# A change to a kernel

A Trainium2 kernel in raw Bass. Each change is traced through the code before it is run; then its result is given, and at the end why.

## The inputs

From the reference program:

~~~python
kernel_name = 'mk_conv_preact_d2_conv_nhwc384_r4_81de7d'
_drawn_inputs = setup_inputs
def setup_inputs(seed: int=0):
    np.random.seed(seed)
    _w = jnp.asarray
    def _rec_inputs():
        import jax
        import jax.numpy as jnp
        _gk = jax.random.key(seed)
        x = -0.0001476 + 0.9999 * jax.random.normal(jax.random.fold_in(_gk, 1), (32, 56, 56, 96), jnp.float32)
        return x
    x = _rec_inputs()
    def _L0_conv_setup():
        import jax, jax.numpy as jnp
        import numpy as np
        B, H, W, C = (32, 56, 56, 96)
        HEADS, K, PAD, STRIDE = (12, 3, 1, 2)
        KK = K * K
        key = jax.random.key(seed)
        ks = jax.random.split(key, 5)
        x = jax.random.normal(ks[0], (B, H, W, C), jnp.float32)
        W_v = jax.random.normal(ks[1], (C, C), jnp.float32) / np.float32(np.sqrt(C))
        W_a = jax.random.normal(ks[2], (C, KK * KK * HEADS), jnp.float32) / np.float32(np.sqrt(C))
        b_a = jnp.zeros((KK * KK * HEADS,), jnp.float32)
        W_o = jax.random.normal(ks[3], (C, C), jnp.float32) / np.float32(np.sqrt(C))
        b_o = jnp.zeros((C,), jnp.float32)
        return {'x': x, 'W_v': W_v, 'W_a': W_a, 'b_a': b_a, 'W_o': W_o, 'b_o': b_o}
    _L0_conv_all = _L0_conv_setup()
    _L0_conv_in = {k: v for k, v in _L0_conv_all.items() if k in ('W_v', 'W_a', 'b_a', 'W_o', 'b_o')}
    del _L0_conv_all
    def _L1_conv_setup():
        import jax, jax.numpy as jnp
        import numpy as np
        from jax import lax
        key = jax.random.key(seed)
        k1, k2 = jax.random.split(key)
        x = jax.random.normal(k1, (16, 28, 28, 96), dtype=jnp.float32)
        w = jax.random.normal(k2, (3, 3, 96, 1), dtype=jnp.float32)
        return {'x': x, 'w': w}
    _L1_conv_all = _L1_conv_setup()
    _L1_conv_in = {k: v for k, v in _L1_conv_all.items() if k in ('w',)}
    del _L1_conv_all
    return {'x': x, 'L0_conv_W_v': _L0_conv_in['W_v'], 'L0_conv_W_a': _L0_conv_in['W_a'], 'L0_conv_b_a': _L0_conv_in['b_a'], 'L0_conv_W_o': _L0_conv_in['W_o'], 'L0_conv_b_o': _L0_conv_in['b_o'], 'L1_conv_w': _L1_conv_in['w']}
def setup_inputs(seed=0):
    import zlib
    import numpy as np
    out = dict(_drawn_inputs(seed))
    spreads = {'L0_conv_b_a': (0.0, 0.58), 'L0_conv_b_o': (0.0, 0.1)}
    factors = {}
    for name, (base, spread) in spreads.items():
        noise = np.random.default_rng([zlib.crc32(name.encode()), seed]).standard_normal(out[name].shape)
        drawn = base * np.exp(spread * noise) if base else spread * noise
        out[name] = jnp.asarray(drawn.astype(out[name].dtype))
    for name, factor in factors.items():
        out[name] = (out[name] * factor).astype(out[name].dtype)
    return out
~~~

## The kernel

This version passes the check below. Parts that the changes do not touch are left out, as marked.

~~~python
import concourse.bass as bass
from concourse import mybir
from contextlib import ExitStack
BATCH, SIDE, CH = 32, 56, 96
HEADS, DIM, TAPS = 12, 8, 3
GROUP = 3
WIN = SIDE // 2
GRID = WIN + 1
PIX = SIDE * SIDE
PAD_P = SIDE + 2
PAD_V = SIDE + 3
TP, TT = 112, PIX // 112
HALF = WIN // 2
UNIT = HALF * WIN
ROWS = (HALF + 1, HALF)
PIX0 = (0, SIDE // 2 - 1)
PIXN = (SIDE // 2 + 2, SIDE // 2 + 1)
V_ROWS = 2 * (HALF - 1) + 5
KK = TAPS * TAPS
QN = KK * HEADS
PN = TAPS * HEADS
CHUNK = 448
SCALE = float(DIM) ** -0.5
AXIS = {
    0: [(0, [(0, 1, 0)]), (1, [(0, 1, 1)]), (2, [(0, 1, 2)])],
    1: [(0, [(0, 2, 0)]), (1, [(0, 2, 1)]), (2, [(0, 2, 2), (1, 0, 0)]), (3, [(1, 0, 1)]), (4, [(1, 0, 2)])],
}
CLASSES = [(1, 1), (1, 0), (0, 1), (0, 0)]
# ... lines 29 to 56 stand in the diff
        def sb(name, shape, dt=F32):
            return ctx.enter_context(nc.sbuf_tensor(name, shape, dt))
        def sem(name):
# ... lines 60 to 66 stand in the diff
        ba = sb("ba", [QN, KK])
        bo = sb("bo", [CH, 1])
        wc = sb("wc", [CH, KK])
        sg = sb("sg", [CH, KK])
        sg2 = sb("sg2", [CH, KK])
        half_neg = sb("half_neg", [CH, 1])
        eps = sb("eps", [CH, 1])
        tok_in = sb("tok_in", [TP, TT, CH])
        tok_out = sb("tok_out", [TP, TT, CH])
        X0 = sb("X0", [CH, PIX])
        XN = sb("XN", [CH, PIXN[0], SIDE])
        X1 = sb("X1", [CH, SIDE, SIDE])
        ACC = sb("ACC", [CH, SIDE, SIDE])
        XP = sb("XP", [CH, PAD_P, PAD_P])
# ... lines 81 to 90 stand in the diff
        nmean = sb("nmean", [CH, 2])
        dev = sb("dev", [CH, 2])
        dev2 = sb("dev2", [CH, 2])
        gvar = sb("gvar", [CH, 2])
        gve = sb("gve", [CH, 2])
        rstd = sb("rstd", [CH, 2])
        shift = sb("shift", [CH, 2])
        bc = [ctx.enter_context(nc.psum_tensor(f"bc{b}", [128, 2, 512], F32)) for b in range(2)]
        acc = [ctx.enter_context(nc.psum_tensor(f"acc{b}", [128, 512], F32)) for b in range(2)]
        side = [ctx.enter_context(nc.psum_tensor(f"side{b}", [128, 512], F32)) for b in range(2)]
        weights_in = sem("weights_in")
        weights_up = sem("weights_up")
        pads_zero = sem("pads_zero")
        bcast_full = sem("bcast_full")
        prod_ready = sem("prod_ready")
        summed = sem("summed")
        y_added = sem("y_added")
        side_full = sem("side_full")
        side_read = sem("side_read")
        xn_ready = sem("xn_ready")
# ... lines 111 to 121 stand in the diff
        acc_init = sem("acc_init")
        x1_init = sem("x1_init")
        xp_ready = sem("xp_ready")
        tapped = sem("tapped")
# ... lines 126 to 143 stand in the diff
            if kind == V and which == 1:
                return s2
            if kind == OUT or (kind in (GA, GB) and which == 2):
                return cv
            return s1
        def until(eng, sm, value):
            if not isinstance(value, int) or value > 0:
                eng.wait_ge(sm, value)
        def skip(eng, sm, n=1):
            eng.drain().then_inc(sm, n)
# ... lines 154 to 156 left out
            with eng.Fori(1, BATCH - 1) as i:
                body(i, True, True, True)
            body(BATCH - 1, False, True, True)
            body(BATCH, False, False, True)
        block = ctx.enter_context(nc.Block())
        @block.sync
        def _(sp):
            for dst, src in ((idn[:, :], ident), (grp[:, :], group), (wv[:, :], W_v), (wo[:, :], W_o),
# ... lines 165 to 171 stand in the diff
            sp.dma_start(wc[:, :], w_conv).then_inc(weights_in, 16)
# ... lines 173 to 180 stand in the diff
            def body(i, s1, s2, cv):
                if s1:
                    until(sp, side_full, use_done(i - 1, IN, 0, 6))
                    sp.dma_start(tok_in[:, :, :], x_v[i + 1]).then_inc(x_in, 16)
                if s2:
                    restack(i, 1)
                if s1:
                    restack(i, 0)
                if cv:
                    until(sp, side_read, use_done(i, OUT, 0, 6))
                    sp.dma_start(out_v[i - 1], tok_out[:, :, :]).then_inc(y_out, 16)
            steps(sp, body)
            sp.wait_ge(y_out, 16 * (BATCH + 1))
        @block.gpsimd
        def _(pool):
            nc.gpsimd.memset(half_neg[:, :], -0.5).then_inc(pads_zero, 1)
            nc.gpsimd.memset(eps[:, :], 1e-5).then_inc(pads_zero, 1)
            nc.gpsimd.memset(XP[:, :, :], 0.0).then_inc(pads_zero, 1)
# ... lines 199 to 205 stand in the diff
                n = 0 if h == 0 else 2
                until(pool, xn_ready, upto(2, i, h + 1))
                until(pool, pool_step, upto(4, i, n))
                r0 = 2 * (HALF if h else 0) - PIX0[h]
                nr = 2 * ROWS[h]
                xv = XN[:, r0:r0 + nr, :].rearrange("c r (w two) -> c r w two", two=2)
                nc.gpsimd.tensor_tensor(pc[:, 0:nr, :], xv[:, :, :, 0], xv[:, :, :, 1],
                                        ALU.add).then_inc(pool_step, 1)
                until(pool, pool_step, upto(4, i, n + 1))
                until(pool, side_full, use_done(i, LOG, 0, KK - 1) if h else use_done(i - 1, LOG, 1, KK - 1))
# ... lines 216 to 228 stand in the diff
                until(pool, side_read, use_done(i, GB, 2 if g else 1, 0))
                nc.gpsimd.tensor_tensor(gve[:, c], eps[:, :], gvar[:, c], ALU.subtract).then_inc(gn_scale, 1)
                until(pool, gn_scale, upto(6, i, n + 1))
                nc.gpsimd.tensor_tensor(rstd[:, c], gve[:, c], half_neg[:, :], ALU.pow).then_inc(gn_scale, 1)
# ... lines 233 to 254 stand in the diff
            act.wait_ge(weights_in, 16 * N_W)
            act.wait_ge(pads_zero, N_PADS)
            def read_use(i, n, kind, which, k):
                bank = side[n % 2]
                until(act, side_full, upto(N_USES, i, n + 1))
                if kind == V:
                    h = which
                    r0, r1 = V_CUTS[h][k], V_CUTS[h][k + 1]
                    if k == 0:
                        until(act, prod_ready, upto(BODY, i, 0 if h else SLOTS))
                    top_row = 1 - h
                    ins = nc.scalar.activation(
                        VAL[h][:, top_row + r0:top_row + r1, 1:1 + SIDE],
# ... lines 268 to 276 stand in the diff
                        until(act, x1_init, upto(1, i, 1))
                    ins = nc.scalar.activation(X0t[:, 4 * k:4 * k + 4, :],
                                               bank[0:CH, 0:4 * TP].rearrange("c (t p) -> c t p", t=4), ACT.Identity)
                elif kind == OUT:
                    if k == 0:
                        act.wait_ge(y_out, 16 * i)
                    ins = nc.scalar.activation(tok_out[:, 4 * k:4 * k + 4, :],
                                               bank[0:TP, 0:4 * CH].rearrange("p (t c) -> p t c", t=4), ACT.Identity)
                else:
                    g = which - 1
# ... lines 287 to 309 stand in the diff
                until(act, pool_step, upto(4, i, 2 * h))
                until(act, side_read, use_done(i, V, 1 - h, 3))
                rows = slice(PIX0[h], PIX0[h] + PIXN[h])
                nc.scalar.activation(XN[:, 0:PIXN[h], :], X0i[:, rows, :], ACT.Identity,
                                     bias=shift[:, 0:1], scale=rstd[:, 0:1]).then_inc(xn_ready, 1)
            def start_acc(i):
                until(act, y_added, upto(8, i, 0))
                nc.scalar.activation(ACC[:, :, :], X1[:, :, :], ACT.Identity).then_inc(acc_init, 1)
            def start_x1(i):
                until(act, acc_init, upto(1, i, 1))
                until(act, side_read, use_done(i - 1, IN, 0, 6))
                nc.scalar.activation(X1[:, :, :], X0i, ACT.Identity, bias=bo[:, 0:1]).then_inc(x1_init, 1)
            def rimmed(i):
                until(act, gn_scale, upto(6, i, 3))
# ... lines 324 to 332 stand in the diff
                            if use_on(kind, which, s1, s2, cv):
# ... lines 334 to 353 stand in the diff
            dve.wait_ge(weights_in, 16 * N_W)
# ... lines 355 to 361 stand in the diff
            nc.vector.tensor_scalar(sg2[:, :], wc[:, :], 0.0, None, ALU.is_lt).then_inc(weights_up, 1)
            dve.wait_ge(weights_up, 5)
            nc.vector.tensor_tensor(sg[:, :], sg[:, :], sg2[:, :], ALU.subtract).then_inc(weights_up, 1)
            dve.wait_ge(weights_up, 6)
            nc.vector.tensor_tensor(sg[:, :], sg[:, :], wc[:, :], ALU.subtract).then_inc(weights_up, 1)
            dve.wait_ge(weights_up, 7)
            nc.vector.tensor_tensor(sg[:, :], sg[:, :], wc[:, :], ALU.add).then_inc(weights_up, 1)
            dve.wait_ge(weights_up, 8)
            dve.wait_ge(pads_zero, N_PADS)
            def product(i, g):
                h, s = divmod(g, SLOTS)
                if s == 0:
                    until(dve, side_read, use_done(i, V, 1, 3) if h else use_done(i - 1, V, 0, 3))
                (_, r0, c0, _), (_, r1, c1, _) = TERMS[2 * s:2 * s + 2]
                v0 = VAL[h][:, r0:r0 + 2 * HALF - 1:2, c0:c0 + 2 * WIN - 1:2]
                v = bass.AP(v0.tensor, v0.offset, [v0.ap[0], [(r1 - r0) * PAD_V + c1 - c0, 2], *v0.ap[1:]])
                until(dve, bcast_full, upto(BODY, i, g + 1))
                until(dve, summed, upto(BODY, i, g + 1 - PRODUCTS))
                b = bc[g % 2][0:CH, :, 0:UNIT].rearrange("c a (i j) -> c a i j", j=WIN)
                nc.vector.tensor_tensor(prod[:, g % PRODUCTS, :, :].rearrange("c a (i j) -> c a i j", j=WIN),
                                        b, v, ALU.mult).then_inc(prod_ready, 1)
            def add_class(i, h, c):
                until(dve, summed, upto(BODY, i, h * SLOTS + LAST[c] + 1))
                if h == 0 and c == 0:
                    until(dve, x1_init, upto(1, i, 1))
                pr, pq = CLASSES[c]
                r0 = 2 * HALF * h + pr
# ... lines 389 to 493 stand in the diff
            pe.wait_ge(weights_in, 16 * N_W)
            pe.wait_ge(weights_up, 2)
            pe.wait_ge(pads_zero, N_PADS)
            def fill_use(i, n, kind, which, k):
                bank = side[n % 2]
                until(pe, side_read, upto(N_USES, i, n - 1))
                if kind == V:
                    h = which
                    r0, r1 = V_CUTS[h][k], V_CUTS[h][k + 1]
                    if k == 0:
                        until(pe, xn_ready, upto(2, i, 0) if h else upto(2, i, 1))
                    last = nc.tensor.matmul(bank[0:CH, 0:(r1 - r0) * SIDE], wv[:, :], XN[:, r0:r1, :],
                                            start=True, stop=True)
                elif kind == LOG:
                    h = which
                    if k == 0:
                        until(pe, pool_step, upto(4, i, 2 * h + 2))
                    last = nc.tensor.matmul(bank[0:QN, 0:ROWS[h] * WIN], wa[:, k, :, :],
                                            pooled[:, 0:ROWS[h], :], start=True, stop=True)
                elif kind == IN:
                    if k == 0:
                        until(pe, x_in, 16 * (i + 2))
                    for t in range(4):
# ... lines 517 to 536 stand in the diff
                    for n, ((si, qi, ki), (sj, qj, kj)) in enumerate(who):
                        last = nc.tensor.matmul(
                            bc[g % 2][0:CH, a, 0:UNIT], sel[:, qj, :],
                            stack[h][:, qi, ki * TAPS + kj, si:si + HALF, sj:sj + WIN],
                            start=(n == 0), stop=(n == len(who) - 1))
# ... lines 542 to 556 stand in the diff
                    h, s = divmod(g, SLOTS)
                    if s2:
                        broadcast(i, g)
                        if g >= LAG:
                            add_up(i, g - LAG)
                    elif s1 and s == 0:
                        skip(pe, bcast_full, SLOTS)
                        skip(pe, summed, SLOTS)
                    if g < LAG and cv:
                        add_up(i - 1, BODY + g - LAG)
                    for n, (at, kind, which, k) in enumerate(USES):
                        if at == g:
                            if use_on(kind, which, s1, s2, cv):
                                fill_use(i, n, kind, which, k)
                            else:
                                skip(pe, side_full)
            steps(pe, body)
_INS = ["x", "L0_conv_W_v", "L0_conv_W_a", "L0_conv_b_a", "L0_conv_W_o", "L0_conv_b_o", "L1_conv_w"]
def kernel(**inputs):
    import numpy as np
    from concourse import bacc
    from concourse.bass_utils import run_bass_kernel_spmd
# ... lines 579 to 587 stand in the diff
        arrays["in_" + name] = np.ascontiguousarray(inputs[name])
    arrays["in_L1_conv_w"] = np.ascontiguousarray(np.asarray(inputs["L1_conv_w"]).reshape(KK, CH).T)
    arrays["ident"], arrays["group"], arrays["select"] = ident, group, select
    for name, a in arrays.items():
        args.append(nc.dram_tensor(name, a.shape, mybir.dt.from_np(a.dtype), kind="ExternalInput").ap())
    args.append(nc.dram_tensor("out", (BATCH, SIDE, SIDE, CH), mybir.dt.float32, kind="ExternalOutput").ap())
    build_program(nc, *args)
    r = run_bass_kernel_spmd(nc, [arrays], core_ids=[0])
    return r.results[0]["out"]
~~~

## The check

Each version is built for the chip and then run in the instruction-level simulator with its race detector on. The run must end, and the outputs must be finite and agree with the reference within bounds. A version can fail by a data race, a semaphore race, a deadlock, NaN or inf, wrong values, a read of memory that it has not written, or a refusal by the build. The simulator fills memory that was never written with NaN and refuses most reads of bytes that still belong to an earlier tile.

## Change 1, to the kernel above

~~~diff
--- before.py
+++ after.py
@@ -29,28 +29,46 @@
 TERMS = [(c, rv, cv, [(r, q) for r in rows for q in cols])
          for c, (pr, pc) in enumerate(CLASSES) for rv, rows in AXIS[pr] for cv, cols in AXIS[pc]]
 SLOTS = len(TERMS) // 2
+NOT_PRE = (0, 4, 14, 24, 30, 31)
 LAST = [max(n for n, t in enumerate(TERMS) if t[0] == c) // 2 for c in range(4)]
 BODY = 2 * SLOTS
-LAG = 2
+LAG = 3
 PRODUCTS = 4
 V_CUTS = ((0, 8, 16, 23, 30), (0, 8, 15, 22, 29))
+PARTS = 2
+PART_UP = 4096.0
+PRE = [s for s in range(SLOTS) if TERMS[2 * s][0] == TERMS[2 * s + 1][0] and s not in NOT_PRE]
 V, LOG, IN, OUT, GA, GB = "values", "logits", "in", "out", "mean", "var"
 USES = sorted(
-    [(0 + k, V, 1, k) for k in range(4)] + [(8, GA, 2, 0), (10, GB, 2, 0)]
-    + [(7 + k, IN, 0, k) for k in range(7)] + [(16, GA, 1, 0), (17, GB, 1, 0)]
-    + [(22 + k, LOG, 0, k) for k in range(KK)]
+    [(0 + k, V, 1, k) for k in range(4)] + [(9, GA, 2, 0), (11, GB, 2, 0)]
+    + [(7 + k, IN, 0, k) for k in range(7)] + [(17, GA, 1, 0), (18, GB, 1, 0)]
+    + [(23 + k, LOG, 0, k) for k in range(KK)]
     + [(SLOTS + k, V, 0, k) for k in range(4)]
-    + [(52 + k // 2, OUT, 0, k) for k in range(7)]
-    + [(SLOTS + 22 + k, LOG, 1, k) for k in range(KK)], key=lambda u: u[0])
+    + [(57 + k, OUT, 0, k) for k in range(7)]
+    + [(SLOTS + 23 + k, LOG, 1, k) for k in range(KK)], key=lambda u: u[0])
 N_USES = len(USES)
 assert N_USES % 2 == 0
+MAX, SUB, SUM, INV = "max", "subtract", "sum", "invert"
+SOFT = sorted([(base + at, what, h, n) for base, h in ((0, 1), (SLOTS, 0)) for what, ats in (
+    (MAX, (0, 1, 2, 3)), (SUB, (4, 5, 6)), (SUM, (8, 9, 10, 11)), (INV, (10, 11, 12, 13)))
+    for n, at in enumerate(ats)], key=lambda p: p[0])
+MUL, LOW = "multiply", "low"
+FINE = [(MUL, 0), (MUL, 1), (MUL, 2), (MUL, 3), (MUL, 4), (MUL, 5), (LOW, 0), (LOW, 1), (LOW, 2),
+        (MUL, 6), (MUL, 7), (MUL, 8), (LOW, 3), (LOW, 4), (LOW, 5), (LOW, 6), (LOW, 7), (LOW, 8)]
+FINE_AT = [14 + n * 13 // 18 for n in range(18)]
+def soft_no(what, h, n):
+    return next(m for m, p in enumerate(SOFT) if p[1:] == (what, h, n)) + 1
+def pre_no(g):
+    h, s = divmod(g, SLOTS)
+    return h * len(PRE) + PRE.index(s) + 1
 def use_no(kind, which, k):
     return next(n for n, u in enumerate(USES) if u[1:] == (kind, which, k))
-TAP_SLOTS = [11, 12, 18, 19, 24, 25, 27, 28, 35, 36, 40, 41, 43, 44, 46, 47, 49, 50]
+TAP_SLOTS = sorted(list(range(13, 32)) + [34, 38, 42, 45] + list(range(46, 57)) + [50, 54])
+assert len(TAP_SLOTS) == 36
 def upto(per_body, i, n):
     return (i + 1) * per_body + n
 def build_program(nc, x, W_v, W_a, b_a, W_o, b_o, w_conv, ident, group, select, out):
-    F32, BF16 = mybir.dt.float32, mybir.dt.bfloat16
+    F32, F16 = mybir.dt.float32, mybir.dt.float16
     ALU, ACT, AX = mybir.AluOpType, mybir.ActivationFunctionType, mybir.AxisListType
     ctx = ExitStack()
     with ctx:
@@ -60,7 +78,7 @@
             return ctx.enter_context(nc.semaphore(name))
         idn = sb("idn", [TP, TP])
         grp = sb("grp", [CH, CH])
-        sel = sb("sel", [3 * PN, TAPS, CH], BF16)
+        sel = sb("sel", [PARTS * PN, TAPS, CH], F16)
         wv = sb("wv", [CH, CH])
         wo = sb("wo", [CH, CH])
         wa = sb("wa", [CH, KK, KK, HEADS])
@@ -81,10 +99,10 @@
         VAL = [sb(f"VAL{h}", [CH, V_ROWS, PAD_V]) for h in range(2)]
         pc = sb("pc", [CH, PIXN[0], WIN])
         pooled = sb("pooled", [CH, ROWS[0], WIN])
-        att = sb("att", [QN, KK * ROWS[0] * WIN])
+        att = sb("att", [QN, KK, ROWS[0] * WIN])
         top = sb("top", [QN, ROWS[0] * WIN])
-        parts = [sb(f"part{p}", [QN, KK, ROWS[0], GRID], BF16) for p in range(3)]
-        stack = [sb(f"stack{h}", [3 * PN, TAPS, KK, HALF + 1, GRID], BF16) for h in range(2)]
+        parts = [sb(f"part{p}", [QN, KK, ROWS[0], GRID], F16) for p in range(PARTS)]
+        stack = [sb(f"stack{h}", [PARTS * PN, TAPS, KK, HALF + 1, GRID], F16) for h in range(2)]
         prod = sb("prod", [CH, PRODUCTS, 2, UNIT])
         stats = sb("stats", [CH, 2, 7, 6])
         mv = sb("mv", [CH, 2, 2])
@@ -111,11 +129,13 @@
         pool_step = sem("pool_step")
         soft_step = sem("soft_step")
         exp_done = sem("exp_done")
+        inv_up = sem("inv_up")
+        scaled = sem("scaled")
         hi_done = sem("hi_done")
-        rest_done = sem("rest_done")
-        mid_done = sem("mid_done")
         lo_done = sem("lo_done")
+        pre_added = sem("pre_added")
         stacked = [sem(f"stacked{h}") for h in range(2)]
+        gn_chunk = sem("gn_chunk")
         gn_stat = sem("gn_stat")
         gn_dev = sem("gn_dev")
         gn_scale = sem("gn_scale")
@@ -126,18 +146,19 @@
         x_in = sem("x_in")
         y_out = sem("y_out")
         N_W = 8 + KK
-        N_PADS = 10
+        N_PADS = 9
         x_v = x.rearrange("b h w c -> b (h w) c").rearrange("b (p t) c -> b p t c", t=TT)
         out_v = out.rearrange("b h w c -> b (h w) c").rearrange("b (p t) c -> b p t c", t=TT)
-        soft_order = ["sub1", "sum1", "inv1", "mul1", "max0", "sub0", "sum0", "inv0", "mul0", "max1"]
         X0t = X0[:, :].rearrange("c (p t) -> c t p", t=TT)
         ACCf = ACC[:, :, :].rearrange("c h w -> c (h w)")
         ACCt = ACCf.rearrange("c (p t) -> c t p", t=TT)
         X0i = X0[:, :].rearrange("c (h w) -> c h w", w=SIDE)
         def a4(h):
-            return att[:, 0:KK * ROWS[h] * WIN].rearrange("r (k i j) -> r k i j", k=KK, j=WIN)
-        def soft(i, name):
-            return upto(10, i, soft_order.index(name) + 1)
+            return att[:, :, 0:ROWS[h] * WIN].rearrange("r k (i j) -> r k i j", j=WIN)
+        def soft_done(i, what, h, n):
+            return upto(len(SOFT), i, soft_no(what, h, n))
+        def turn(h):
+            return 0 if h else 1
         def use_done(i, kind, which, k):
             return upto(N_USES, i, use_no(kind, which, k) + 1)
         def use_on(kind, which, s1, s2, cv):
@@ -165,7 +186,7 @@
                              (bo[:, :], b_o.rearrange("(c o) -> c o", o=1)),
                              (tok_out[0:CH, 0:11, :].rearrange("c a b -> c (a b)")[:, 0:KK * QN], W_a)):
                 sp.dma_start(dst, src).then_inc(weights_in, 16)
-            sp.dma_start(tok_in[0:3 * PN, 0:TAPS, :], select).then_inc(weights_in, 16)
+            sp.dma_start(tok_in[0:PARTS * PN, 0:TAPS, :], select).then_inc(weights_in, 16)
             ba_v = b_a.rearrange("(n q k) -> q n k", n=HEADS, q=KK)
             for q in range(KK):
                 sp.dma_start(ba[q * HEADS:(q + 1) * HEADS, :], ba_v[q]).then_inc(weights_in, 16)
@@ -173,8 +194,8 @@
             sp.sem_inc(y_out, 16)
             sp.wait_ge(weights_up, 2)
             def restack(i, h):
-                for p, ready in enumerate((hi_done, mid_done, lo_done)):
-                    until(sp, ready, upto(2, i, 1 if h else 2))
+                for p, (ready, n) in enumerate(((hi_done, 3), (lo_done, KK))):
+                    until(sp, ready, upto(2 * n, i, n * (turn(h) + 1)))
                     for q in range(TAPS):
                         sp.dma_start(stack[h][p * PN:(p + 1) * PN, q, :, 0:ROWS[h], :],
                                      parts[p][q * PN:(q + 1) * PN, :, 0:ROWS[h], :]).then_inc(stacked[h], 16)
@@ -199,7 +220,7 @@
             for h in range(2):
                 nc.gpsimd.memset(VAL[h][:, :, :], 0.0).then_inc(pads_zero, 1)
                 nc.gpsimd.memset(stack[h][:, :, :, :, :], 0.0).then_inc(pads_zero, 1)
-            for p in range(3):
+            for p in range(PARTS):
                 nc.gpsimd.memset(parts[p][:, :, :, :], 0.0).then_inc(pads_zero, 1)
             pool.wait_ge(pads_zero, N_PADS)
             def pooling(i, h):
@@ -216,13 +237,23 @@
                 pv = pc[:, 0:nr, :].rearrange("c (r two) w -> c r two w", two=2)
                 nc.gpsimd.tensor_tensor(pooled[:, 0:ROWS[h], :], pv[:, :, 0, :], pv[:, :, 1, :],
                                         ALU.add).then_inc(pool_step, 1)
-            def split(i, h, first):
-                n = 1 if first else 2
-                av, hi, mid, lo = a4(h), *(p[:, :, 0:ROWS[h], 0:WIN] for p in parts)
-                until(pool, hi_done, upto(2, i, n))
-                nc.gpsimd.tensor_tensor(av, av, hi, ALU.subtract).then_inc(rest_done, 1)
-                until(pool, mid_done, upto(2, i, n))
-                nc.gpsimd.tensor_tensor(lo, av, mid, ALU.subtract).then_inc(lo_done, 1)
+            def fine(i, h, what, k):
+                n = ROWS[h] * WIN
+                m = KK * turn(h)
+                if what == MUL:
+                    until(pool, inv_up, upto(2, i, turn(h) + 1))
+                    a = att[:, k, 0:n]
+                    nc.gpsimd.tensor_tensor(a, a, top[:, 0:n], ALU.mult).then_inc(scaled, 1)
+                else:
+                    until(pool, hi_done, upto(6, i, 3 * turn(h) + k // 3 + 1))
+                    if k == 0:
+                        until(pool, stacked[1 - h], 96 * (i + 1))
+                    nc.gpsimd.tensor_tensor(parts[1][:, k, 0:ROWS[h], 0:WIN], a4(h)[:, k], parts[0][:, k, 0:ROWS[h], 0:WIN],
+                                            ALU.subtract).then_inc(lo_done, 1)
+            def pre_add(i, g):
+                until(pool, prod_ready, upto(BODY, i, g + 1))
+                p = prod[:, g % PRODUCTS, :, :]
+                nc.gpsimd.tensor_tensor(p[:, 0, :], p[:, 0, :], p[:, 1, :], ALU.add).then_inc(pre_added, 1)
             def norm_scale(i, g):
                 n = 0 if g else 3
                 c = slice(g, g + 1)
@@ -233,22 +264,29 @@
                 until(pool, gn_scale, upto(6, i, n + 2))
                 nc.gpsimd.tensor_tensor(shift[:, c], nmean[:, c], rstd[:, c], ALU.mult).then_inc(gn_scale, 1)
             def body(i, s1, s2, cv):
-                if cv:
-                    norm_scale(i, 1)
-                else:
-                    skip(pool, gn_scale, 3)
-                if s2:
-                    split(i, 1, True)
-                else:
-                    skip(pool, rest_done)
-                    skip(pool, lo_done)
-                if s1:
-                    norm_scale(i, 0)
-                    pooling(i, 0)
-                    split(i, 0, False)
-                    pooling(i, 1)
-                else:
-                    skip(pool, gn_scale, 3)
+                for g in range(BODY):
+                    h, s = divmod(g, SLOTS)
+                    on = s1 if h else s2
+                    for n, at in enumerate(FINE_AT):
+                        if at == s:
+                            if on:
+                                fine(i, 1 - h, *FINE[n])
+                            else:
+                                skip(pool, scaled if FINE[n][0] == MUL else lo_done)
+                    for at, do, sm, n, which in ((11, lambda: norm_scale(i, 1), gn_scale, 3, cv),
+                                                 (18, lambda: norm_scale(i, 0), gn_scale, 3, s1),
+                                                 (20, lambda: pooling(i, 0), pool_step, 2, s1),
+                                                 (51, lambda: pooling(i, 1), pool_step, 2, s1)):
+                        if at == g:
+                            if which:
+                                do()
+                            else:
+                                skip(pool, sm, n)
+                    if s in PRE:
+                        if s2:
+                            pre_add(i, g)
+                        elif s == PRE[0]:
+                            skip(pool, pre_added, len(PRE))
             steps(pool, body)
         @block.scalar
         def _(act):
@@ -268,9 +306,8 @@
                         bank[0:CH, 0:(r1 - r0) * SIDE].rearrange("c (r w) -> c r w", w=SIDE), ACT.Identity)
                 elif kind == LOG:
                     h, cols = which, ROWS[which] * WIN
-                    if k == 0:
-                        until(act, lo_done, upto(2, i, h + 1))
-                    ins = nc.scalar.activation(att[:, k * cols:(k + 1) * cols], bank[0:QN, 0:cols],
+                    until(act, lo_done, upto(2 * KK, i, KK * h + k + 1))
+                    ins = nc.scalar.activation(att[:, k, 0:cols], bank[0:QN, 0:cols],
                                                ACT.Identity, bias=ba[:, k:k + 1])
                 elif kind == IN:
                     if k == 0:
@@ -287,23 +324,21 @@
                     ins = nc.scalar.activation((nmean if kind == GA else gvar)[:, g:g + 1], bank[0:CH, 0:1],
                                                ACT.Identity)
                 ins.then_inc(side_read, 1)
-            def expo(i, h, first):
-                n = 1 if first else 2
-                a = att[:, 0:KK * ROWS[h] * WIN]
-                until(act, soft_step, soft(i, f"sub{h}"))
+            def expo(i, h, n):
+                a = att[:, 3 * n:3 * n + 3, 0:ROWS[h] * WIN]
+                until(act, soft_step, soft_done(i, SUB, h, n))
                 nc.scalar.activation(a, a, ACT.Exp, scale=SCALE).then_inc(exp_done, 1)
-            def top_part(i, h, first):
-                n = 1 if first else 2
-                until(act, soft_step, soft(i, f"mul{h}"))
-                if h:
-                    until(act, stacked[0], 144 * (i + 1))
-                else:
-                    until(act, stacked[1], 144 * (i + 1))
-                until(act, bcast_full, upto(BODY, i, 0 if h else SLOTS))
-                nc.scalar.activation(parts[0][:, :, 0:ROWS[h], 0:WIN], a4(h), ACT.Identity).then_inc(hi_done, 1)
-            def mid_part(i, h, first):
-                until(act, rest_done, upto(2, i, 1 if first else 2))
-                nc.scalar.activation(parts[1][:, :, 0:ROWS[h], 0:WIN], a4(h), ACT.Identity).then_inc(mid_done, 1)
+            def scale_up(i, h, n):
+                until(act, soft_step, soft_done(i, INV, h, 3))
+                t = top[:, 0:ROWS[h] * WIN]
+                nc.scalar.activation(t, t, ACT.Identity, scale=PART_UP).then_inc(inv_up, 1)
+            def first_part(i, h, n):
+                until(act, scaled, upto(2 * KK, i, KK * turn(h) + 3 * n + 3))
+                if n == 0:
+                    until(act, stacked[1 - h], 96 * (i + 1))
+                    until(act, bcast_full, upto(BODY, i, 0 if h else SLOTS))
+                nc.scalar.activation(parts[0][:, 3 * n:3 * n + 3, 0:ROWS[h], 0:WIN], a4(h)[:, 3 * n:3 * n + 3],
+                                     ACT.Identity).then_inc(hi_done, 1)
             def normed(i, h):
                 if h == 0:
                     until(act, gn_scale, upto(6, i, 6))
@@ -324,9 +359,13 @@
                 nc.scalar.activation(XP[:, 1:1 + SIDE, 1:1 + SIDE], ACC[:, :, :], ACT.Identity,
                                      bias=shift[:, 1:2], scale=rstd[:, 1:2]).then_inc(xp_ready, 1)
             def body(i, s1, s2, cv):
-                more = {2: ("acc", cv), 3: ("exp1", s2), 4: ("x1", s2), 9: ("hi1", s2), 12: ("xp", cv),
-                        15: ("mid1", s2), 19: ("xn0", s1), 34: ("exp0", s1), 41: ("hi0", s1),
-                        47: ("mid0", s1), 49: ("xn1", s1)}
+                more = [(3, start_acc, (i,), acc_init, cv), (4, start_x1, (i,), x1_init, s2),
+                        (12, rimmed, (i,), xp_ready, cv), (19, normed, (i, 0), xn_ready, s1),
+                        (50, normed, (i, 1), xn_ready, s1)]
+                for base, h, on in ((0, 1, s2), (SLOTS, 0, s1)):
+                    more += [(base + 4 + n, expo, (i, h, n), exp_done, on) for n in range(3)]
+                    more += [(base + 13, scale_up, (i, h, 0), inv_up, on)]
+                    more += [(base + at, first_part, (i, h, n), hi_done, on) for n, at in enumerate((16, 18, 22))]
                 for g in range(BODY):
                     for n, (at, kind, which, k) in enumerate(USES):
                         if at == g:
@@ -334,20 +373,12 @@
                                 read_use(i, n, kind, which, k)
                             else:
                                 skip(act, side_read)
-                    if g in more:
-                        name, on = more[g]
-                        do, sm = {
-                            "acc": (lambda: start_acc(i), acc_init), "x1": (lambda: start_x1(i), x1_init),
-                            "xp": (lambda: rimmed(i), xp_ready),
-                            "exp1": (lambda: expo(i, 1, True), exp_done), "exp0": (lambda: expo(i, 0, False), exp_done),
-                            "hi1": (lambda: top_part(i, 1, True), hi_done), "hi0": (lambda: top_part(i, 0, False), hi_done),
-                            "mid1": (lambda: mid_part(i, 1, True), mid_done), "mid0": (lambda: mid_part(i, 0, False), mid_done),
-                            "xn0": (lambda: normed(i, 0), xn_ready), "xn1": (lambda: normed(i, 1), xn_ready),
-                        }[name]
-                        if on:
-                            do()
-                        else:
-                            skip(act, sm)
+                    for at, do, what, sm, on in more:
+                        if at == g:
+                            if on:
+                                do(*what)
+                            else:
+                                skip(act, sm)
             steps(act, body)
         @block.vector
         def _(dve):
@@ -355,7 +386,7 @@
             wa_in = tok_out[0:CH, 0:11, :].rearrange("c a b -> c (a b)")[:, 0:KK * QN]
             nc.vector.tensor_scalar(wa[:, :, :, :], wa_in.rearrange("c (n q k) -> c k q n", n=HEADS, q=KK),
                                     0.25, None, ALU.mult).then_inc(weights_up, 1)
-            nc.vector.tensor_copy(sel[:, :, :], tok_in[0:3 * PN, 0:TAPS, :]).then_inc(weights_up, 1)
+            nc.vector.tensor_copy(sel[:, :, :], tok_in[0:PARTS * PN, 0:TAPS, :]).then_inc(weights_up, 1)
             nc.vector.tensor_scalar(wc[:, :], wc[:, :], -1.0, 1.0, ALU.max, ALU.min).then_inc(weights_up, 1)
             dve.wait_ge(weights_up, 3)
             nc.vector.tensor_scalar(sg[:, :], wc[:, :], 0.0, None, ALU.is_gt).then_inc(weights_up, 1)
@@ -389,105 +420,88 @@
                 xv = X1[:, r0:r0 + 2 * HALF - 1:2, pq:pq + 2 * WIN - 1:2]
                 nc.vector.tensor_tensor(xv, acc[c % 2][0:CH, 0:UNIT].rearrange("c (i j) -> c i j", j=WIN), xv,
                                         ALU.add).then_inc(y_added, 1)
-            def soft_max(i, h):
-                until(dve, side_read, use_done(i, LOG, h, KK - 1))
-                until(dve, soft_step, soft(i, f"max{h}") - 1)
-                n = ROWS[h] * WIN
-                nc.vector.tensor_reduce(top[:, 0:n], att[:, 0:KK * n].rearrange("r (k n) -> r n k", k=KK), AX.X,
-                                        ALU.max).then_inc(soft_step, 1)
-            def soft_sub(i, h):
-                n = ROWS[h] * WIN
-                until(dve, soft_step, soft(i, f"sub{h}") - 1)
-                a = att[:, 0:KK * n].rearrange("r (k n) -> r k n", k=KK)
-                nc.vector.tensor_tensor(a, a, top[:, 0:n].unsqueeze(1).broadcast_to([QN, KK, n]),
-                                        ALU.subtract).then_inc(soft_step, 1)
-            def soft_sum(i, h, first):
-                n = ROWS[h] * WIN
-                until(dve, exp_done, upto(2, i, 1 if first else 2))
-                nc.vector.tensor_reduce(top[:, 0:n], att[:, 0:KK * n].rearrange("r (k n) -> r n k", k=KK), AX.X,
-                                        ALU.add).then_inc(soft_step, 1)
-            def soft_div(i, h):
-                n = ROWS[h] * WIN
-                a = att[:, 0:KK * n].rearrange("r (k n) -> r k n", k=KK)
-                until(dve, soft_step, soft(i, f"sum{h}"))
-                nc.vector.reciprocal(top[:, 0:n], top[:, 0:n]).then_inc(soft_step, 1)
-                until(dve, soft_step, soft(i, f"inv{h}"))
-                nc.vector.tensor_tensor(a, a, top[:, 0:n].unsqueeze(1).broadcast_to([QN, KK, n]),
-                                        ALU.mult).then_inc(soft_step, 1)
-            def channel_stats(i, g):
-                n = 0 if g else 3
+            def soft(i, what, h, n):
+                w = ROWS[h] * WIN
+                c = slice(n * w // 4, (n + 1) * w // 4)
+                by_key = att[:, :, 0:w]
+                if what == MAX:
+                    if n == 0:
+                        until(dve, side_read, use_done(i, LOG, 0, KK - 1) if h == 0 else use_done(i - 1, LOG, 1, KK - 1))
+                        until(dve, scaled, upto(2 * KK, i, 0 if h else KK))
+                    ins = nc.vector.tensor_reduce(top[:, c], by_key.rearrange("r k n -> r n k")[:, c, :], AX.X, ALU.max)
+                elif what == SUB:
+                    if n == 0:
+                        until(dve, soft_step, soft_done(i, MAX, h, 3))
+                    a = by_key[:, 3 * n:3 * n + 3, :]
+                    ins = nc.vector.tensor_tensor(a, a, top[:, 0:w].unsqueeze(1).broadcast_to([QN, 3, w]), ALU.subtract)
+                elif what == SUM:
+                    if n == 0:
+                        until(dve, exp_done, upto(6, i, 3 * turn(h) + 3))
+                    ins = nc.vector.tensor_reduce(top[:, c], by_key.rearrange("r k n -> r n k")[:, c, :], AX.X, ALU.add)
+                else:
+                    until(dve, soft_step, soft_done(i, SUM, h, n))
+                    ins = nc.vector.reciprocal(top[:, c], top[:, c])
+                ins.then_inc(soft_step, 1)
+            def channel_stats(i, g, k):
                 if g:
                     until(dve, acc_init, upto(1, i, 1))
                 else:
                     until(dve, side_read, use_done(i, IN, 0, 6))
                 src = ACCf if g else X0[:, :]
-                for k in range(7):
-                    last = nc.vector.bn_stats(stats[:, g, k, :], src[:, CHUNK * k:CHUNK * (k + 1)])
-                last.then_inc(gn_stat, 1)
+                nc.vector.bn_stats(stats[:, g, k, :], src[:, CHUNK * k:CHUNK * (k + 1)]).then_inc(gn_chunk, 1)
             def channel_means(i, g):
                 nc.vector.bn_aggr(mv[:, g, :], stats[:, g, :, :].rearrange("c a b -> c (a b)")).then_inc(gn_stat, 1)
             def group_dev(i, g):
-                n = 0 if g else 3
+                n = 0 if g else 2
                 c = slice(g, g + 1)
                 until(dve, side_read, use_done(i, GA, 2 if g else 1, 0))
-                until(dve, gn_stat, upto(6, i, n + 2))
+                until(dve, gn_stat, upto(4, i, n + 1))
                 nc.vector.tensor_tensor(dev[:, c], mv[:, g, 0:1], nmean[:, c], ALU.add).then_inc(gn_dev, 1)
                 until(dve, gn_dev, upto(2, i, 1 if g else 2))
                 nc.vector.scalar_tensor_tensor(dev2[:, c], dev[:, c], dev[:, c], mv[:, g, 1:2], ALU.mult,
                                                ALU.add).then_inc(gn_stat, 1)
             def tap(i, n):
-                t, part = divmod(n, 2)
+                t, part = divmod(n, 4)
                 ty, tx = divmod(t, TAPS)
-                r0 = part * (SIDE // 2)
+                r0 = part * (SIDE // 4)
                 if n == 0:
                     until(dve, xp_ready, upto(1, i, 1))
-                until(dve, tapped, upto(18, i, n - 1))
-                a = ACC[:, r0:r0 + SIDE // 2, :]
-                nc.vector.scalar_tensor_tensor(a, XP[:, r0 + ty:r0 + ty + SIDE // 2, tx:tx + SIDE], sg[:, t:t + 1], a,
+                until(dve, tapped, upto(36, i, n - 3))
+                a = ACC[:, r0:r0 + SIDE // 4, :]
+                nc.vector.scalar_tensor_tensor(a, XP[:, r0 + ty:r0 + ty + SIDE // 4, tx:tx + SIDE], sg[:, t:t + 1], a,
                                                ALU.mult, ALU.add).then_inc(tapped, 1)
             add_at = {min(LAST[c] + LAG + 1, SLOTS - 1): c for c in range(3)}
             def body(i, s1, s2, cv):
-                plan = {0: ("sub1", s2), 2: ("stats1", cv), 3: ("mean1", cv), 5: ("sum1", s2), 7: ("div1", s2), 9: ("dev1", cv),
-                        15: ("stats0", s1), 16: ("mean0", s1), 17: ("dev0", s1), 31: ("max0", s1), 32: ("sub0", s1),
-                        36: ("sum0", s1), 38: ("div0", s1), 63: ("max1", s1)}
-                do = {"sub1": lambda: soft_sub(i, 1), "sum1": lambda: soft_sum(i, 1, True), "div1": lambda: soft_div(i, 1),
-                      "sub0": lambda: soft_sub(i, 0), "sum0": lambda: soft_sum(i, 0, False), "div0": lambda: soft_div(i, 0),
-                      "max0": lambda: soft_max(i, 0), "max1": lambda: soft_max(i, 1),
-                      "stats1": lambda: channel_stats(i, 1), "mean1": lambda: channel_means(i, 1), "mean0": lambda: channel_means(i, 0), "dev1": lambda: group_dev(i, 1),
-                      "stats0": lambda: channel_stats(i, 0), "dev0": lambda: group_dev(i, 0)}
+                plan = [(at, soft, (i, what, h, n), soft_step, s2 if h else s1) for at, what, h, n in SOFT]
+                plan += [(4 + k, channel_stats, (i, 1, k), gn_chunk, cv) for k in range(5)]
+                plan += [(7 + k, channel_stats, (i, 1, 5 + k), gn_chunk, cv) for k in range(2)]
+                plan += [(8, channel_means, (i, 1), gn_stat, cv), (10, group_dev, (i, 1), gn_stat, cv)]
+                plan += [(14 + k // 4, channel_stats, (i, 0, k), gn_chunk, s1) for k in range(7)]
+                plan += [(16, channel_means, (i, 0), gn_stat, s1), (18, group_dev, (i, 0), gn_stat, s1)]
+                plan += [(at, tap, (i, n), tapped, cv) for n, at in enumerate(TAP_SLOTS)]
                 for g in range(BODY):
                     h, s = divmod(g, SLOTS)
-                    if g == 3 and cv:
-                        until(dve, gn_stat, upto(6, i, 1))
+                    if g == 8 and cv:
+                        until(dve, gn_chunk, upto(14, i, 7))
                     if g == 16 and s1:
-                        until(dve, gn_stat, upto(6, i, 4))
+                        until(dve, gn_chunk, upto(14, i, 14))
                     if s2:
                         product(i, g)
-                    else:
-                        if s == 0 and s1:
-                            skip(dve, prod_ready, SLOTS)
-                            skip(dve, y_added, 4)
+                    elif s == 0 and s1:
+                        skip(dve, prod_ready, SLOTS)
+                        skip(dve, y_added, 4)
                     if s2 and s in add_at:
                         add_class(i, h, add_at[s])
                     if s == 2 and (s2 if h else cv):
                         add_class(i if h else i - 1, 1 - h, 3)
-                    if g in plan:
-                        name, on = plan[g]
-                        if on:
-                            do[name]()
-                        elif name.startswith("stats") or name.startswith("mean"):
-                            skip(dve, gn_stat)
-                        elif name.startswith("dev"):
-                            skip(dve, gn_stat)
-                            skip(dve, gn_dev)
-                        else:
-                            skip(dve, soft_step, 2 if name.startswith("div") else 1)
-                    for n, at in enumerate(TAP_SLOTS):
+                    for at, do, what, sm, on in plan:
                         if at == g:
-                            if cv:
-                                tap(i, n)
+                            if on:
+                                do(*what)
                             else:
-                                skip(dve, tapped)
+                                if do is group_dev:
+                                    skip(dve, gn_dev)
+                                skip(dve, sm)
             steps(dve, body)
         @block.tensor
         def _(pe):
@@ -517,20 +531,20 @@
                         last = nc.tensor.transpose(bank[0:CH, t * TP:(t + 1) * TP], tok_in[:, 4 * k + t, :], idn[:, :])
                 elif kind == OUT:
                     if k == 0:
-                        until(pe, tapped, upto(18, i, 18))
+                        until(pe, tapped, upto(36, i, 36))
                     for t in range(4):
                         last = nc.tensor.transpose(bank[0:TP, t * CH:(t + 1) * CH], ACCt[:, 4 * k + t, :],
                                                    idn[0:CH, 0:CH])
                 else:
                     g = which - 1
-                    until(pe, gn_stat, upto(6, i, (0 if g else 3) + (2 if kind == GA else 3)))
+                    until(pe, gn_stat, upto(4, i, (0 if g else 2) + (1 if kind == GA else 2)))
                     src = mv[:, g, 0:1] if kind == GA else dev2[:, g:g + 1]
                     last = nc.tensor.matmul(bank[0:CH, 0:1], grp[:, :], src, start=True, stop=True)
                 last.then_inc(side_full, 1)
             def broadcast(i, g):
                 h, s = divmod(g, SLOTS)
                 if s == 0:
-                    until(pe, stacked[h], 144 * (i + 1))
+                    until(pe, stacked[h], 96 * (i + 1))
                 until(pe, prod_ready, upto(BODY, i, g - 1))
                 for a in range(2):
                     _, _, _, who = TERMS[2 * s + a]
@@ -542,15 +556,18 @@
                 last.then_inc(bcast_full, 1)
             def add_up(i, g):
                 h, s = divmod(g, SLOTS)
-                until(pe, prod_ready, upto(BODY, i, g + 1))
-                for a in range(2):
+                if s in PRE:
+                    until(pe, pre_added, upto(2 * len(PRE), i, pre_no(g)))
+                else:
+                    until(pe, prod_ready, upto(BODY, i, g + 1))
+                for a in range(1 if s in PRE else 2):
                     t = 2 * s + a
                     c = TERMS[t][0]
                     first = t == 0 or TERMS[t - 1][0] != c
                     if first:
                         until(pe, y_added, upto(8, i, 4 * h + c - 1))
                     last = nc.tensor.matmul(acc[c % 2][0:CH, 0:UNIT], wo[:, :], prod[:, g % PRODUCTS, a, :],
-                                            start=first, stop=(t == len(TERMS) - 1 or TERMS[t + 1][0] != c))
+                                            start=first, stop=s == LAST[c] and (s in PRE or t == 2 * s + 1 or TERMS[t + 1][0] != c))
                 last.then_inc(summed, 1)
             def body(i, s1, s2, cv):
                 for g in range(BODY):
@@ -579,9 +596,9 @@
     ident = np.eye(TP, dtype=np.float32)
     chan = np.arange(CH)
     group = np.where(chan[:, None] // GROUP == chan[None, :] // GROUP, np.float32(-1.0 / GROUP), np.float32(0.0))
-    row = np.arange(3 * PN)
+    row = np.arange(PARTS * PN)
     select = ((row[:, None, None] // HEADS % TAPS == np.arange(TAPS)[None, :, None])
-              & (row[:, None, None] % HEADS == chan[None, None, :] // DIM)).astype(np.float32)
+              & (row[:, None, None] % HEADS == chan[None, None, :] // DIM)) * np.float32(1 / PART_UP)
     nc = bacc.Bacc("TRN2", target_bir_lowering=False, num_devices=1)
     arrays, args = {}, []
     for name in _INS:
~~~

### Trace

1. The hunks in order.
- Constants: LAG 2→3, PARTS 2, PRE and NOT_PRE, USES moved, the SOFT and FINE schedules, 36 TAP_SLOTS.
- Buffers: `sel`, `parts`, `stack` become fp16 with two parts; `att` gets a fixed key stride.
- Semaphores: `inv_up`, `scaled`, `pre_added`, `gn_chunk` are added; `rest_done` and `mid_done` go. N_PADS becomes 9.
- sync: restack counts become 96 per body.
- gpsimd: `fine`, `pre_add`, a slot loop.
- scalar: `expo` and `first_part` in thirds, `scale_up`, LOG waits per key.
- vector: softmax in pieces, `channel_stats` per chunk on `gn_chunk`, `gn_stat` 6→4 per body, quarter taps.
- tensor: `add_up` reads one plane for PRE slots, with new stop flags.
- host: `select` scaled by 1/4096.

2. Terms. The classes have 25, 15, 15 and 9 terms, 64 in all, so SLOTS is 32 and BODY is 64. LAST is [12, 19, 27, 31]. Slots 12 and 27 mix classes. PRE has 32 − 2 − 6 = 24 slots. Does `add_up` start and stop correctly? Slot 12 stops class 0 at t=24 and starts class 1 at t=25. Slot 19 is in PRE, equals LAST[1], and stops. Slot 20 starts because TERMS[39] is class 1. Slot 31 is not in PRE: t=62 gives no stop and t=63 stops through `t == 2 * s + 1`. Closed.

3. The `prod` ring. Product g waits `summed` at g−3, which is `add_up(g-4)`, issued by the tensor queue at step g−1. `pre_add` waits `prod_ready` at g+1, and `add_up` waits `pre_added`, so reuse of the plane follows the Pool write through `summed`. The skip gives 24 per half, 48 per body, which matches `upto(2 * len(PRE), ...)`. Closed. Class 3 is added at s == 2, and `add_up` of slot 31 is issued at step s=2 with LAG 3, so that pair also meets.

4. Pads and restack. Memsets are half_neg, eps, XP, two VAL, two stack, two parts: 9, equal to N_PADS. A restack makes 2 parts × 3 DMAs × 16 = 96. Body −1 restacks h=0 to 96, and body 0 waits 96·1 before using it. h=1 reaches 96 in body 0 before slot 32. Closed.

5. Softmax. Does MAX overwrite `top` while Pool multiplies by it? MAX waits `scaled` at 0 or KK of the body, so the earlier half's nine MULs are done. `scale_up` waits INV 3, and Pool's MUL waits `inv_up`. SUM waits the three exps, each of which follows its SUB. FINE_AT runs 14 to 26. LOW 0 falls at 18 and follows `first_part` 0 (slot 16), which needs MUL 0..2 at slots 14, 14, 15. LOG k waits LOW k through `lo_done`. No cycle and no unordered pair appears.

6. Uses. The total is 44, even. The 36 taps end at slot 56 and OUT begins at 57 waiting `tapped` at 36. Tap n waits count n−3, that is tap n−4 on the same 14 rows. Closed.

7. `gn_stat` has 4 per body: means 1, dev 1, means 0, dev 0. GA waits for 1 or 3 and GB for 2 or 4. `group_dev` waits the same counts. For the norm of image channels at 14..18: chunks k=0..3 fall at slot 14 and 4..6 at slot 15, since the position is `14 + k // 4`. The wait at `g == 16` asks for 14. In body −1 the seven skipped plus seven real increments give 14. Met.

8. The other group of chunks. The plan has `(4 + k, channel_stats, (i, 1, k), gn_chunk, cv) for k in range(5)`, so k=0,1,2,3,4 at slots 4,5,6,7,8. It then has `(7 + k, channel_stats, (i, 1, 5 + k), gn_chunk, cv) for k in range(2)`, so chunks 5 and 6 at slots 7 and 8. `channel_means` is at slot 8. Where does the wait stand relative to them? The slot loop begins with:
`if g == 8 and cv:` / `until(dve, gn_chunk, upto(14, i, 7))`
This comes before `product(i, g)` and before the `for at, do, what, sm, on in plan` loop of the same slot.

9. Count by hand. Bodies −1 and 0 have cv false, so the wait is not emitted; each adds 7 skipped increments and 7 real ones. `gn_chunk` is 28 when body 1 starts, the first with cv. Slots 4, 5, 6 add one each and slot 7 adds two (k=3 and k=5): 33. At g=8 the vector queue waits for upto(14, 1, 7) = 2·14 + 7 = 35. The missing two increments are chunk 4 and chunk 6, both placed in slot 8 behind this wait on the same queue.

10. Can anything else raise `gn_chunk`? Its only increments are in `channel_stats` and in the vector engine's `skip` for that plan entry. Both are emitted by the blocked queue. Does a surplus from earlier bodies exist? Each body gives exactly 14, as `upto` assumes, so none does. The wait cannot be met, and all other engines soon stop: product 8 is never issued, so `prod_ready` stays short.

11. Could something fail before body 1, slot 8? fp16 `sel` holds 2^-12, a normal fp16 value. The matmul operands are both fp16 with fp32 PSUM output. `parts[1]` is written by Pool SBUF to SBUF, with no PSUM operand, which the Trainium skill (GPSIMD page) forbids. SBUF shrinks by one part of 9·15·29·2 = 7830 bytes. Pool's `norm_scale` at 11 and 18 sits before `pre_add` of that slot, but the tensor queue reaches the GB fills first, because `add_up` lags by three. Bodies −1 and 0 thus run through on the printed lines.

12. Weighing. The ring of `prod` and the in-place Pool sum are ordered by `pre_added` and `summed`. The certain fault is the wait at g == 8, which demands 7 chunks when only 5 have been issued. It holds on every schedule from the first body with cv. The forecast is a deadlock of the vector queue on `gn_chunk`, in body 1.

Verdict before the run: it deadlocks (chance of passing: 3 in 100).

### Result

The version deadlocked.

~~~text
DeadlockException: Deadlock detected!
simulate(): machine quiescent with 11 timeline(s) still parked — deadlock:
  Core 0: DVE waits for an instruction of its own.
  The program has branches, so an instruction said to be still to come may never run.
  Core 0: DVE is stuck at I-2321 (RegisterAlu, just before kernel.py:412): gn_chunk (Sem120) is 33 and must be >= 35. DVE I-2289 (BNStats, kernel.py:451) adds 1 on each pass of its loop, and DVE is stuck in that loop at I-2321; 41 more instructions would add to it.
  Core 0: ACT is stuck at I-1335 (Activation, kernel.py:324): side_full (Sem107) is 94 and must be >= 95. PE I-3992 (Matmult, kernel.py:519) adds 1 on each pass of its loop, and PE is stuck in that loop at I-4128; 131 more instructions would add to it.
  Core 0: PL is stuck at I-480 (TensorTensor, kernel.py:256): prod_ready (Sem104) is 136 and must be >= 137. DVE I-2239 (TensorTensor, kernel.py:412) adds 1 on each pass of its loop, and DVE is stuck in that loop at I-2321; 127 more instructions would add to it.
  Core 0: SP is stuck at I-120 (DMACopy, kernel.py:200): hi_done (Sem115) is 12 and must be >= 15. ACT I-1379 (Activation, kernel.py:340) would add 1, but comes 20 instructions after I-1335, where ACT is stuck; 17 more instructions would add to it.
  Core 0: PE is
~~~

## Trying a fix

Step 9 found this fault: DVE's `gn_chunk` stands at 33 and must reach 35, with the fourth and sixth chunks behind the `g == 8` wait. The repair must put that wait after all seven chunks and before `bn_aggr`. The `g == 16` wait already follows its chunks.

~~~diff
--- before.py
+++ after.py
@@ -451,4 +451,6 @@
                 nc.vector.bn_stats(stats[:, g, k, :], src[:, CHUNK * k:CHUNK * (k + 1)]).then_inc(gn_chunk, 1)
             def channel_means(i, g):
+                if g:
+                    until(dve, gn_chunk, upto(14, i, 7))
                 nc.vector.bn_aggr(mv[:, g, :], stats[:, g, :, :].rearrange("c a b -> c (a b)")).then_inc(gn_stat, 1)
             def group_dev(i, g):
@@ -482,6 +484,4 @@
                 for g in range(BODY):
                     h, s = divmod(g, SLOTS)
-                    if g == 8 and cv:
-                        until(dve, gn_chunk, upto(14, i, 7))
                     if g == 16 and s1:
                         until(dve, gn_chunk, upto(14, i, 14))
~~~

At slot 8 the plan lists both remaining chunks before `channel_means`, so the count is 35 when the wait for 35 is reached. The threshold is unchanged and `bn_aggr` still reads only finished `stats`. GA is filled at slot 9, later than the mean, so no cycle forms. No buffer or count changes. The remaining risk is a second fault in the bodies with `cv`, such as the quarter taps or the OUT drain, which have not run yet. Chance of passing: 87 in 100.

The patched version passed the check.

The pass confirms that `gn_chunk` and what body 1 had hidden hold in the simulator; the patched version was not run on a chip. The patch cures the order with the same count. The wait now comes after `product(i, 8)` and right behind the last chunk. The cause's "the fourth and sixth chunks" is wrong: indices 4 and 6 are the fifth and seventh. Moving those chunks before slot 8 would also serve.

## Why change 1 failed

A queue cannot pass a wait whose missing increments stand later on that same queue. The rule comes from the code, and the message confirms it. Before the change all seven `bn_stats` were issued in one call at slot 2, with one increment on the last, so the wait at the head of slot 3 came after them. The Trainium skill (Debugging Trainium Hangs) lists an unsatisfiable semaphore wait as a cause of hangs, so a chip would hang too (not run).

The trace in hindsight. The forecast was right, and by the real cause. Steps 8 to 10 decided it, and they hold.

One statement is false, in step 7. After "GA waits for 1 or 3 and GB for 2 or 4" it says "`group_dev` waits the same counts". On `gn_stat`, `group_dev` waits 1 or 3, by `upto(4, i, n + 1)` with n = 0 or 2, and itself makes the second increment.

Step 9's "Bodies −1 and 0 have cv false" rests on left-out lines of `steps`; the message's count agrees with it. The patched version settles the doubts on the `prod` ring and softmax for the simulator only.

To carry over. When work is spread over slots in a plan and a count wait is placed at the head of a slot, on the one queue that raises the semaphore, count the increments issued strictly before that wait on that queue. Entries in the wait's own slot come too late if the plan runs after it.
